# A change to a kernel

A Trainium2 kernel in raw Bass. Each change is traced through the code before it is run; then its result is given, and at the end why.

## The inputs

From the reference program:

~~~python
kernel_name = 'mk_xattn_ffn_d2_seqx_r8_d4b351'
~~~

The reference program's inputs, by name, type and shape:

~~~text
x: float32 [8, 256, 128]
ctx_512: float32 [8, 256, 64]
L0_xattn_Wk: float32 [128, 128]
L0_xattn_bk: float32 [128]
L0_xattn_Wq: float32 [128, 128]
L0_xattn_bq: float32 [128]
L0_xattn_Wv: float32 [128, 128]
L0_xattn_bv: float32 [128]
L0_xattn_Wck: float32 [64, 128]
L0_xattn_bck: float32 [128]
L0_xattn_Wcq: float32 [128, 128]
L0_xattn_bcq: float32 [128]
L0_xattn_Wcv: float32 [64, 128]
L0_xattn_bcv: float32 [128]
L0_xattn_Wp: float32 [128, 128]
L0_xattn_bp: float32 [128]
L0_ffn_W_router: float32 [128, 8]
L0_ffn_b_router: float32 [8]
L0_ffn_W1: float32 [8, 128, 512]
L0_ffn_b1: float32 [8, 512]
L0_ffn_W2: float32 [8, 512, 128]
L0_ffn_b2: float32 [8, 128]
L1_xattn_Wq: float32 [128, 128]
L1_xattn_bq: float32 [128]
L1_xattn_Wk: float32 [64, 128]
L1_xattn_bk: float32 [128]
L1_xattn_Wv: float32 [64, 128]
L1_xattn_bv: float32 [128]
L1_ffn_Wq: float32 [16, 64, 128]
L1_ffn_Wk: float32 [16, 64, 128]
L1_ffn_Wv: float32 [8, 64, 128]
L1_ffn_Ws: float32 [16, 8, 128]
L1_ffn_Wd: float32 [16, 8, 128]
L1_ffn_Wo: float32 [8, 128, 64]
~~~

## The kernel

This version passes the check below. Parts that the changes do not touch are left out, as marked.

~~~python
from contextlib import ExitStack
import concourse.bass as bass
from concourse import mybir
F32 = mybir.dt.float32
F32R = mybir.dt.float32r
BF16 = mybir.dt.bfloat16
I32 = mybir.dt.int32
ALU = mybir.AluOpType
ACT = mybir.ActivationFunctionType
AX = mybir.AxisListType.X
P = 128
MASKED = -1.0e30
# ... lines 13 to 16 left out
def transformer_program(nc, a, out):
    B, T, C = a["x"].shape
    CC = a["ctx_512"].shape[2]
    H = 16
    D = C // H
    NT = T // P
    G = H // 4
    E = a["L0_ffn_W_router"].shape[1]
    F = a["L0_ffn_W1"].shape[2]
    FC = F // P
    HB, DH, _ = a["L1_ffn_Wq"].shape
# ... lines 28 to 30 left out
    assert (C, T, D, DH, NT, HB, E) == (P, 2 * P, 8, 64, 2, 16, 8)
    ctx = ExitStack()
    with ctx:
        def sb(name, shape, dt=F32):
            return ctx.enter_context(nc.sbuf_tensor(name, shape, dt))
        def sem(name):
            return ctx.enter_context(nc.semaphore(name))
        banks = [ctx.enter_context(nc.psum_tensor(f"bank{i}", [P, 512], F32)) for i in range(8)]
        BA, BB = banks[:4], banks[4:]
# ... lines 40 to 43 left out
        ones = sb("ones", [1, P])
        w_stack = sb("w_stack", [P, 4, G, P])
        wv0 = sb("wv0", [P, P])
        wcv0 = sb("wcv0", [CC, P])
        wp0 = sb("wp0", [P, P])
        w_router = sb("w_router", [P, E])
        w1 = sb("w1", [P, E, F])
        w2 = sb("w2", [P, E, FC, P])
        b2 = sb("b2", [E, P])
        wq1 = sb("wq1", [P, P])
        wk1 = sb("wk1", [CC, P])
        wv1 = sb("wv1", [CC, P])
        wqk_t = sb("wqk_t", [P, 2, PR, P])
# ... lines 57 to 63 stand in the diff
        b1_rows = sb("b1_rows", [E * FC, P])
        b1_c = sb("b1_c", [P, E * FC])
        bqk_rows = sb("bqk_rows", [2, P])
        bqk_c = sb("bqk_c", [P, 2])
        rank = sb("rank", [P, E])
        ident_r = sb("ident_r", [P, P], F32R)
        shift_c = sb("shift_c", [P, 1])
        x_f = sb("x_f", [P, NT, C])
        cx_f = sb("cx_f", [P, NT, CC])
        x_a = sb("x_a", [P, NT, C])
        xnT_a = sb("xnT_a", [P, T])
        cxT_a = sb("cxT_a", [CC, T])
        hi_part = sb("hi_part", [P, 4, T])
        qs = sb("qs", [P, 2, G, T], F32R)
        ks = sb("ks", [P, 2, G, T], F32R)
        DV = D + 1
        va = sb("va", [P, 2, NT, H * DV + 32 - DV])
        negmax = sb("negmax", [P, 3 * D + P + 32])
# ... lines 82 to 87 stand in the diff
        lg = sb("lg", [P, NT, E])
        m1 = sb("m1", [P, NT])
        ex = sb("ex", [P, NT, E])
        wr = sb("wr", [P, NT, E])
        wrT = sb("wrT", [E, T])
        top_a = [sb(f"top_a{i}", [P, NT * E]) for i in range(4)] + [sb("top_am", [P, NT])]
        hT = pa[:, 0:4, :].rearrange("p u (c n) -> p u c n", c=2)
        x_mid = sb("x_mid", [P, NT, C])
        p1 = pa[:, 0, :].rearrange("p (t n) -> p t n", t=NT)
        p1T = pa[:, 1, :].rearrange("p (t n) -> p t n", t=NT)
        q1T, k1T = pa[:, 2, 0:T], pa[:, 2, T:2 * T]
        v1 = pa[:, 3, 0:NT * P].rearrange("p (t n) -> p t n", t=NT)
# ... lines 100 to 102 left out
        x_b = sb("x_b", [P, NT, C])
# ... lines 104 to 135 left out
        ln = {s: dict(stat=sb(f"stat_{s}", [P, NT, 6]), mv=sb(f"mv_{s}", [P, NT, 2]), ve=sb(f"ve_{s}", [P, NT]),
                      sq=sb(f"sq_{s}", [P, NT]), half=sb(f"half_{s}", [P, NT]), rstd=sb(f"rstd_{s}", [P, NT]),
                      xn=sb(f"xn_{s}", [P, NT, C]) if s != "f" else None) for s in "abf"}
# ... lines 139 to 141 left out
        bstack = atf[0:1, 0:4 * G * P].rearrange("p (k n) -> p k n", k=4)
        brow_raw = hi_part[0:1, 0:2, :].rearrange("p a n -> p (a n)").rearrange("p (k n) -> p k n", k=4)
        lo_row = hi_part[0:1, 2:4, :].rearrange("p a n -> p (a n)")[:, 0:3 * P].rearrange("p (k n) -> p k n", k=3)
        raw0 = bd[:, 0:4 * P].rearrange("p (k n) -> p k n", k=4)
        rawqk = pb[:, 0:4, :].rearrange("p a n -> p (a n)").rearrange("p (k r n) -> p k r n", k=2, r=PR)
        rawv = pb[:, 4, :].rearrange("p (r n) -> p r n", r=4)
        rawg = pb[:, 5, 0:2 * P].rearrange("p (r n) -> p r n", r=2)
        rawo = pb[:, 6:8, :].rearrange("p a n -> p (a n)").rearrange("p (e s d) -> p e s d", e=E, s=2)
        s_w = sem("s_w")
        s_experts = sem("s_experts")
        s_const = sem("s_const")
        s_fill = sem("s_fill")
# ... lines 154 to 159 stand in the diff
                 "a_b2", "b_xn", "b_xt", "b_xc", "c_qk", "c_qc", "c_s1", "c_m1", "c_e1", "c_pt", "c_pc", "c_o1",
                 "b_g", "b_gc", "b_sg", "b_pvj", "b_pvc", "b_qkp", "b_hi", "b_lo", "b_s", "b_mx", "b_ct", "b_cc",
                 "b_st", "b_ex", "b_vm", "b_pv", "b_at", "b_z", "b_zt", "b_zc", "b_ro", "b_xo", "a_out", "b_x1", "f_xn", "f_xt",
                 "b_mw", "b_pd", "b_pr", "b_bz", "b_md", "b_dm", "b_do", "b_mm", "b_ve", "b_vd", "b_vr", "b_ad", "b_ar0", "b_ar1"]
        S = {n: sem(n) for n in names}
        first_sem = min(s.num for s in S.values())
        assert max(s.num for s in S.values()) - first_sem == len(names) - 1
        seq_sems = range(first_sem, first_sem + len(names))
        with nc.Block() as block:
            loads = [
                (raw0[:, Q0, :], a["L0_xattn_Wq"]), (raw0[:, K0, :], a["L0_xattn_Wk"]),
                (raw0[:, QC, :], a["L0_xattn_Wcq"]), (raw0[0:CC, KC, :], a["L0_xattn_Wck"]),
                (brow_raw[0:1, Q0, :], a["L0_xattn_bq"].unsqueeze(0)), (brow_raw[0:1, K0, :], a["L0_xattn_bk"].unsqueeze(0)),
                (brow_raw[0:1, QC, :], a["L0_xattn_bcq"].unsqueeze(0)), (brow_raw[0:1, KC, :], a["L0_xattn_bck"].unsqueeze(0)),
                (brow[0:1, 0, :], a["L0_xattn_bv"].unsqueeze(0)), (brow[0:1, 1, :], a["L0_xattn_bcv"].unsqueeze(0)),
                (brow[0:1, 2, :], a["L0_xattn_bp"].unsqueeze(0)), (brow[0:1, 3, :], a["L1_xattn_bv"].unsqueeze(0)),
                (brow[0:1, 4, 0:E], a["L0_ffn_b_router"].unsqueeze(0)),
                (b1_rows[:, :], a["L0_ffn_b1"].rearrange("e (c n) -> (e c) n", n=P)),
                (bqk_rows[0:1, :], a["L1_xattn_bq"].unsqueeze(0)), (bqk_rows[1:2, :], a["L1_xattn_bk"].unsqueeze(0)),
                (wv0[:, :], a["L0_xattn_Wv"]), (wcv0[:, :], a["L0_xattn_Wcv"]), (wp0[:, :], a["L0_xattn_Wp"]),
                (w_router[:, :], a["L0_ffn_W_router"]), (b2[:, :], a["L0_ffn_b2"]),
                (wq1[:, :], a["L1_xattn_Wq"]), (wk1[:, :], a["L1_xattn_Wk"]), (wv1[:, :], a["L1_xattn_Wv"]),
# ... lines 182 to 195 left out
            turned_to = [wqk_t[:, k, 4 * i:4 * i + 4, :].rearrange("p r n -> p (r n)") for k in range(2) for i in range(2)]
            turned_to += [wv_t[:, :]] + [wo_t[:, 4 * i:4 * i + 4, :].rearrange("p r n -> p (r n)") for i in range(2)]
# ... lines 198 to 202 left out
            def _(sp):
                for dst, src in loads:
                    sp.dma_start(dst, src).then_inc(s_w, 16)
            @block.gpsimd
            def _(pool):
# ... lines 208 to 210 left out
                nc.gpsimd.memset(ones[:, :], 1.0).then_inc(s_const, 1)
# ... lines 212 to 227 left out
            def _(dve):
# ... lines 229 to 241 left out
                                              brow_raw[:, kind, :].rearrange("p (h d) -> p h d", d=D)).then_inc(s_spread, 1)
                    if kind in (K0, KC):
                        nc.vector.memset(b[:, :, 3 * D:3 * D + 1], 1.0).then_inc(s_spread, 1)
                nc.vector.memset(lo_row[:, 0, :].rearrange("p (j r) -> p j r", r=32)[:, :, 2 * D:3 * D], 1.0).then_inc(s_spread, 1)
                nc.vector.memset(lo_row[:, 1, :].rearrange("p (j r) -> p j r", r=32)[:, :, D:2 * D], 1.0).then_inc(s_spread, 1)
                dve.wait_ge(s_const, N_CONST)
                nc.vector.tensor_copy(ident_b[:, :], ident[:, :]).then_inc(s_spread, 1)
                nc.vector.tensor_copy(ident_r[:, :], ident[:, :]).then_inc(s_spread, 1)
                nc.vector.memset(lo_row[:, 2, :].rearrange("p (j r) -> p j r", r=32)[:, :, 3 * D:3 * D + 1], 1.0).then_inc(s_spread, 1)
                dve.wait_ge(s_turn, 1)
                nc.vector.tensor_copy(bias_c[:, :], banks[0][:, 0:4 * G]).then_inc(s_spread, 1)
                nc.vector.tensor_copy(lo_c[:, :], banks[0][:, 4 * G:4 * G + 2]).then_inc(s_spread, 1)
# ... lines 254 to 259 stand in the diff
                                            lo_c[:, kind % 2:kind % 2 + 1], None, ALU.mult).then_inc(s_spread, 1)
# ... lines 261 to 266 stand in the diff
                    act.dma_start(dst, src).then_inc(s_experts, 16)
                act.wait_ge(s_turn, len(turned_to) + 2)
                nc.scalar.copy(wgate_t[:, :, :].rearrange("p k n -> p (k n)"), banks[1][:, 0:2 * P]).then_inc(s_turnc, 1)
            @block.tensor
            def _(pe):
                pe.wait_ge(s_w, 16 * len(loads))
                pe.wait_ge(s_const, N_CONST)
                pe.wait_ge(s_spread, N_SPREAD)
                for i in range(4 * G):
                    pe.matmul(banks[0][:, i:i + 1], bstack[0:1, i // G, (i % G) * P:(i % G + 1) * P], ones[0:1, 0:1],
# ... lines 277 to 282 stand in the diff
                    for r, src in enumerate(srcs):
                        mm = pe.transpose(banks[1 + n % 7][:, r * P:(r + 1) * P], src, ident[:, :])
                    mm.then_inc(s_turn, 1)
                pe.wait_ge(s_turnc, 1)
# ... lines 287 to 292 stand in the diff
                link(nc.vector.bn_stats(n["stat"][:, t, :], inp[:, t, :]), wait=(t == NT - 1))
            for t in range(NT):
                link(nc.vector.bn_aggr(n["mv"][:, t, :], n["stat"][:, t, :]), wait=(t == NT - 1))
            link(nc.vector.tensor_scalar(n["ve"][:, :], n["mv"][:, :, 1], EPS, None, ALU.add))
            link(nc.vector.tensor_scalar(n["rstd"][:, :].bitcast(I32), n["ve"][:, :].bitcast(I32), -0.5, float(RSQRT_MAGIC),
                                         ALU.mult, ALU.add))
        def norm_root(link, s):
            n = ln[s]
            ve, sq, half, rstd = n["ve"], n["sq"], n["half"], n["rstd"]
            for step in range(3):
                link(nc.vector.tensor_tensor(sq[:, :], rstd[:, :], rstd[:, :], ALU.mult))
                link(nc.vector.scalar_tensor_tensor(half[:, :], sq[:, :], -0.5, ve[:, :], ALU.mult, ALU.mult))
                link(nc.vector.scalar_tensor_tensor(rstd[:, :], half[:, :], 1.5, rstd[:, :], ALU.add, ALU.mult))
# ... lines 306 to 311 left out
        def top2_vector(link, vals, n, bufs):
            f1, f2, ta, tb = [b[:, 0:n * E].rearrange("p (n e) -> p n e", e=E) for b in bufs[:4]]
            v, m = vals.rearrange("p (n e) -> p n e", e=E), bufs[4][:, 0:n]
            def wide(s):
                return s.unsqueeze(2).broadcast_to([P, n, E])
            ranks = rank[:, :].unsqueeze(1).broadcast_to([P, n, E])
            for f, src in ((f1, v), (f2, ta)):
                link(nc.vector.tensor_reduce(m, src, AX, ALU.max))
                link(nc.vector.tensor_tensor(tb, src, wide(m), ALU.is_ge))
                link(nc.vector.tensor_tensor(tb, tb, ranks, ALU.mult))
                link(nc.vector.tensor_reduce(m, tb, AX, ALU.max))
                link(nc.vector.tensor_tensor(f, tb, wide(m), ALU.is_equal))
                if f is f1:
                    link(nc.vector.scalar_tensor_tensor(ta, f, MASKED, v, ALU.mult, ALU.add))
            link(nc.vector.tensor_tensor(f1, f1, f2, ALU.add))
        MAXS = [(CROSS, qt, j, gp) for qt in range(NT) for gp in range(2) for j in range(4)]
# ... lines 328 to 334 left out
        HEADS_OUT = [(0, CROSS), (1, CROSS), (0, SELF), (1, SELF), (2, CROSS), (3, CROSS), (2, SELF), (3, SELF)]
# ... lines 336 to 344 left out
        RUNS = {"a_max": 2, "a_score": 7, "a_expert": 4, "b_score": 2}
        HOLD = {
            "a_stack": 1.0, "a_values": 1.29, "a_max": (3.44, 7.52, 2.92, 10.2), "a_shift": 3,
            "a_score": (1.92, 2.01), "a_lastpv": 2.07, "a_heads": 4.0, "a_project": 1.88, "a_norm2": 4.26,
            "a_norm2_apply": 1.04, "a_router": 6.19, "a_expert": (4, 4.01), "a_b2": 12, "c_norm": 3.31,
            "f_norm": 0.77, "f_load": 0, "c_norm_apply": 1.29, "c_qkv": 3.77, "f_norm_apply": 1, "c_max": 1.57, "c_turn": 1.62,
# ... lines 351 to 356 left out
        STEPS_A = [("a_stack", u) for u in range(8)] + [("a_values", 0)]
        STEPS_A += [("a_max", m) for m in range(NBLK)] + [("a_shift", 0)]
        STEPS_A += [("a_score", n) for n in range(2 * PER_J)] + [("a_lastpv", 0), ("a_heads", 0), ("a_project", 0)]
        STEPS_A += [("f_load", 0), ("a_norm2", 0), ("a_norm2_apply", 0), ("a_router", 0)]
        STEPS_A += [("a_expert", e) for e in range(E)] + [("a_b2", 0)]
        STEPS_A += [("c_norm", 0), ("f_norm", 0), ("c_norm_apply", 0), ("c_qkv", 0), ("f_norm_apply", 0),
# ... lines 363 to 379 left out
        def sequences(steps, seq_f, seq_a, seq_b):
            taken = {"f": seq_f, "a": seq_a, "c": seq_a, "b": seq_b}
            steps = [(name, i) for name, i in steps if taken[name[0]] is not None]
            with nc.Block(no_gpsimd_drain=True) as block:
                @block.sync
                def _(sp):
                    if seq_f is not None:
                        sp.dma_start(cx_f[:, :, :], ctx_tiles[:, bass.ds(seq_f * NT, NT), :]).then_inc(S["f_in"], 16)
                    def f_load(_):
                        if seq_a is not None:
                            sp.wait_ge(S["a_x1"], 1)
                        sp.dma_start(x_f[:, :, :], x_tiles[:, bass.ds(seq_f * NT, NT), :]).then_inc(S["f_in"], 16)
# ... lines 392 to 440 left out
                    def b_out(_):
                        sp.wait_ge(S["b_xo"], NT)
                        sp.dma_start(out_tiles[:, bass.ds(seq_b * NT, NT), :], x_b[:, :, :]).then_inc(S["a_out"], 16)
                        sp.wait_ge(S["a_out"], 16)
                    own = dict(f_load=f_load, b_gates=b_gates, b_split=b_split, b_top2=b_top2, b_max=b_max, b_mix=b_mix,
                               b_attend=b_attend, b_weigh=b_weigh, b_out=b_out)
                    for name, i in steps:
                        if name in own:
                            own[name](i)
                @block.tensor
                def _(pe):
                    def turn_tokens(bank, src, done):
# ... lines 453 to 460 stand in the diff
                    def f_norm_apply(_):
                        pe.wait_ge(S["f_in"], 32)
                        if seq_a is not None:
                            pe.wait_ge(S["c_qc"], 3)
                        for t in range(NT):
                            pe.transpose(BA[2][0:CC, T + t * P:T + (t + 1) * P], cx_f[:, t, :], ident[:, :])
                        pe.wait_ge(S["f_xn"], 1)
                        turn_tokens(BA[2], xn_a, S["f_xt"])
                    def a_stack(u):
                        kind = KINDS[u // 2]
                        if u >= 4:
                            pe.wait_ge(S["a_split"], 2 * (u - 4) + 2)
                        for c in range(2):
                            g = 2 * (u % 2) + c
                            rows, rhs = (CC, cxT_a) if kind == KC else (P, xnT_a)
                            mm = pe.matmul(BA[u % 4][:, c * T:(c + 1) * T], w_stack[0:rows, kind, g, :], rhs[:, :],
                                           start=True, stop=True)
                        mm.then_inc(S["a_pj"], 1)
                    def a_values(_):
                        pe.wait_ge(S["a_split"], 10)
                        for sc in range(2):
# ... lines 482 to 489 stand in the diff
                        if m == 0:
                            pe.wait_ge(S["a_split"], 16)
                            pe.wait_ge(S["a_vc"], 1)
                        else:
                            pe.wait_ge(S["a_mx"], 4 * m)
                        strips = [slice(32 * j, 32 * j + 32) for j in range(4)]
                        if gp is None:
                            for g in range(4):
                                for j in range(4):
                                    pe.matmul(BA[j][:, g * P:(g + 1) * P], qs[strips[j], sc, g, 0:P], ks[strips[j], sc, g, 0:P],
                                              start=(g == 0), stop=True, skip_group_check=True)
                            for j in range(4):
                                add_mask(BA[j][:, :].rearrange("p (g k) -> p g k", g=4), mask_qk, 4).then_inc(S["a_s"], 1)
                            return
                        for c in range(2):
                            g = 2 * gp + c
                            for j in range(4):
                                mm = pe.matmul(BA[j][:, c * T:(c + 1) * T], qs[strips[j], sc, g, qt * P:(qt + 1) * P],
                                               ks[strips[j], sc, g, :], start=(c == 0), stop=True, skip_group_check=True)
                                if c == 1 and sc == CROSS:
                                    mm.then_inc(S["a_s"], 1)
                        if sc == SELF:
# ... lines 512 to 514 left out
                    def a_shift(_):
                        pe.wait_ge(S["a_mx"], NS)
                        for m in range(4):
                            qt, sc = m // 2, m % 2
                            for g in range(G):
                                i = (qt * 2 + sc) * G + g
                                mm = pe.transpose(BA[m][:, g * P:(g + 1) * P], negmax[:, i:i + P], ident[:, :])
                            mm.then_inc(S["a_ct"], 1)
                    def values(n):
                        j, sc = HEADS_OUT[n]
                        bank, pair, i = BA[2 + n % 2], j // 2, j % 2
                        pe.wait_ge(S["a_ex"], 2 * PER_J * pair + (8 if sc == CROSS else 2 * PER_J))
                        if n >= 2:
                            pe.wait_ge(S["a_ot"], n - 1)
                        for kt in range(NT):
                            for g in range(G):
                                h = 4 * g + j
                                dst = bank[32 * g:32 * g + 32, 0:T]
                                if sc == CROSS:
# ... lines 534 to 536 left out
                                else:
                                    rhs = pa[:, tile_at(pair, 6, i), g * P:(g + 1) * P]
                                    dst = bank[32 * g:32 * g + 32, P:T]
                                mm = pe.matmul(dst, va[:, sc, kt, h * DV:h * DV + 32], rhs, start=(kt == 0),
                                               stop=(sc == SELF or kt == 1), skip_group_check=True)
                        mm.then_inc(S["a_pv"], 1)
                    def a_score(n):
# ... lines 544 to 565 left out
                        else:
                            for g in range(G):
# ... lines 568 to 575 left out
                        values(6)
                        values(7)
                    def a_heads(_):
                        pe.wait_ge(S["a_ot"], 8)
                        for m in range(4):
                            qt, sc = m // 2, m % 2
                            for j in range(4):
                                mm = pe.transpose(BA[m][:, j * P:(j + 1) * P], oT[sc][:, j, qt * P:(qt + 1) * P], ident[:, :])
                            mm.then_inc(S["a_tr"], 1)
                    def a_project(_):
                        pe.wait_ge(S["a_y"], 2)
                        turn_tokens(BA[0], y, S["a_yt"])
# ... lines 588 to 595 stand in the diff
                        turn_tokens(BA[2], xn_a, S["a_xt"])
                    def hidden(u):
                        e, fp = u // 2, u % 2
                        if u >= 2:
                            pe.wait_ge(S["a_ha"], u - 1)
                        for c in range(2):
                            f = (2 * fp + c) * P
                            mm = pe.matmul(BA[u % 2][:, c * T:(c + 1) * T], w1[:, e, f:f + P], xnT_a[:, :],
                                           start=True, stop=True)
                        mm.then_inc(S["a_h"], 1)
                    def a_router(_):
# ... lines 607 to 614 stand in the diff
                        hidden(0)
                        hidden(1)
                    def a_expert(e):
                        if e + 1 < E:
                            hidden(2 * e + 2)
                            hidden(2 * e + 3)
                        pe.wait_ge(S["a_ha"], 2 * e + 2)
                        if e == 1:
                            pe.wait_ge(S["a_lgc"], 1)
                        if e >= 2:
                            pe.wait_ge(S["a_acc"], e - 1)
                        for t in range(NT):
# ... lines 627 to 635 left out
                            mm = pe.transpose(BA[0][0:E, t * P:(t + 1) * P], wr[:, t, :], ident[:, :])
                        mm.then_inc(S["a_wt"], 1)
                        pe.wait_ge(S["a_wtc"], 1)
                        for t in range(NT):
                            mm = pe.matmul(BA[1][:, t * P:(t + 1) * P], wrT[:, t * P:(t + 1) * P], b2[:, :], start=True, stop=True)
                        mm.then_inc(S["a_b2"], 1)
                    def c_norm_apply(_):
                        pe.wait_ge(S["a_xn"], 2)
                        turn_tokens(BA[0], xn_a, S["a_xt"])
                    def c_qkv(_):
                        pe.wait_ge(S["a_xc"], 2)
                        pe.matmul(BA[1][:, 0:T], wq1[:, :], xnT_a[:, :], start=True, stop=True)
# ... lines 648 to 655 stand in the diff
                        for t in range(NT):
                            mm = pe.matmul(BA[3][:, t * T:(t + 1) * T], q1T[:, t * P:(t + 1) * P], k1T[:, :], start=True, stop=True)
                        mm.then_inc(S["c_s1"], 1)
                    def c_turn(_):
                        pe.wait_ge(S["c_e1"], 2)
                        for kt in range(NT):
                            for qt in range(NT):
                                mm = pe.transpose(BA[0][:, kt * T + qt * P:kt * T + (qt + 1) * P], p1[:, qt, kt * P:(kt + 1) * P],
                                                  ident[:, :])
                        mm.then_inc(S["c_pt"], 1)
                    def c_out(_):
                        pe.wait_ge(S["c_pc"], 1)
# ... lines 668 to 676 left out
                    def b_gates(_):
                        pe.wait_ge(S["b_xc"], 1)
                        for t in range(NT):
                            mm = pe.matmul(BB[3][:, t * T:(t + 1) * T], xnT_b[:, t * P:(t + 1) * P],
                                           wgate_t[:, :, :].rearrange("p k n -> p (k n)"), start=True, stop=True)
# ... lines 682 to 713 left out
                    def b_score(pr):
# ... lines 715 to 725 left out
                        for i in range(2):
                            c = 64 * i + 2 * pr + i
                            pe.matmul(BB[i][:, :].rearrange("p (k q) -> p k q", k=NT),
                                      ident_r[halves[i], c:c + 1].broadcast_to([64, P]),
                                      cT[halves[i], :].unsqueeze(1).broadcast_to([64, NT, T]), start=False, stop=True,
# ... lines 731 to 782 left out
                    own = dict(f_norm_apply=f_norm_apply, a_stack=a_stack, a_values=a_values, a_max=a_max, a_shift=a_shift,
                               a_score=a_score, a_lastpv=a_lastpv, a_heads=a_heads, a_project=a_project, a_norm2_apply=a_norm2_apply,
# ... lines 785 to 788 left out
                    for name, i in steps:
                        if name in own:
                            own[name](i)
                @block.scalar
                def _(act):
                    def f_norm_apply(_):
                        act.wait_ge(S["f_xt"], 1)
                        nc.scalar.copy(xnT_a[:, :], BA[2][:, 0:T])
                        nc.scalar.copy(cxT_a[:, :], BA[2][0:CC, T:2 * T])
                    def a_stack(u):
                        act.wait_ge(S["a_pj"], u + 1)
                        kind = KINDS[u // 2]
                        for c in range(2):
                            n, k = 2 * u + c, kind * G + 2 * (u % 2) + c
# ... lines 803 to 807 left out
                    def a_values(_):
                        act.wait_ge(S["a_vp"], 1)
                        nc.scalar.copy(va[:, :, :, 0:H * DV].rearrange("p s t (h d) -> p (s t) h d", d=DV)[:, :, :, 0:D],
                                       BA[0][:, :].rearrange("p (a h d) -> p a h d", a=4, d=D)).then_inc(S["a_vc"], 1)
                    def a_score(n):
# ... lines 813 to 817 left out
                    def a_project(_):
                        act.wait_ge(S["a_yt"], 1)
                        nc.scalar.copy(yT[:, :], BA[0][:, 0:T]).then_inc(S["a_yc"], 1)
                    def a_norm2_apply(_):
                        act.wait_ge(S["a_xt"], 1)
                        nc.scalar.copy(xnT_a[:, :], BA[2][:, 0:T]).then_inc(S["a_xc"], 1)
# ... lines 824 to 841 left out
                    def c_norm_apply(_):
                        act.wait_ge(S["a_xt"], 2)
                        nc.scalar.copy(xnT_a[:, :], BA[0][:, 0:T]).then_inc(S["a_xc"], 1)
                    def c_qkv(_):
# ... lines 846 to 849 left out
                        nc.scalar.copy(v1[:, :, :].rearrange("p t n -> p (t n)"), BA[2][:, 0:2 * P]).then_inc(S["c_qc"], 1)
# ... lines 851 to 855 left out
                    def c_turn(_):
                        act.wait_ge(S["c_pt"], 1)
                        nc.scalar.copy(p1T[:, :, :].rearrange("p t n -> p (t n)"), BA[0][:, :]).then_inc(S["c_pc"], 1)
                    def b_norm_apply(_):
                        act.wait_ge(S["b_xt"], 1)
                        nc.scalar.copy(xnT_b[:, :], BB[2][:, 0:T]).then_inc(S["b_xc"], 1)
                    def b_gates(_):
                        for t in range(NT):
                            act.wait_ge(S["b_pvj"], t + 1)
                            nc.scalar.copy(pvs[:, t, :], BB[t][:, :]).then_inc(S["b_pvc"], 1)
                        act.wait_ge(S["b_gc"], 1)
                        nc.scalar.activation(eg[:, :, :], gates[:, 0, :, :], ACT.Exp, scale=-1.0).then_inc(S["b_sg"], 1)
                    def b_split(u):
                        act.wait_ge(S["b_qkp"], u + 1)
                        r = 2 * (u % 4)
                        nc.scalar.copy(qk_hi[:, u // 4, r:r + 2, :].rearrange("p r n -> p (r n)"),
# ... lines 872 to 878 left out
                    def b_mix(half):
                        for t in range(NT):
                            act.wait_ge(S["b_mm"], NT * half + t + 1)
                            nc.scalar.copy(vb[:, t, 8 * half:8 * half + 8, 0:DH],
                                           BB[2 + t][:, :].rearrange("p (g d) -> p g d", d=DH)).then_inc(S["b_ve"], 1)
                    def b_gather(half):
                        act.wait_ge(S["b_z"], half + 1)
                        nc.scalar.copy(zT[:, :, 64 * half:64 * half + 64].rearrange("p e (g s) -> p g s e", s=T8),
                                       BB[half][:, :].rearrange("p (g s e) -> p g s e", s=T8, e=E)).then_inc(S["b_zc"], 1)
                    own = dict(f_norm_apply=f_norm_apply, a_stack=a_stack, a_values=a_values, a_score=a_score, a_project=a_project,
# ... lines 889 to 891 left out
                    for name, i in steps:
                        if name in own:
                            own[name](i)
                @block.gpsimd
                def _(pool):
# ... lines 897 to 902 left out
                    own = dict(b_gates=b_gates, b_mix=b_mix)
                    for name, i in steps:
                        if name in own:
                            own[name](i)
                @block.vector
                def _(dve):
                    chain = [0]
                    def link(ins, wait=True):
                        chain[0] += 1
                        ins.then_inc(S["v_link"], 1)
                        if wait:
                            dve.wait_ge(S["v_link"], chain[0])
                    def halves(bank):
                        return bank[:, 0:T].rearrange("p (t n) -> p t n", t=NT)
                    def f_norm(_):
                        dve.wait_ge(S["f_in"], 32)
                        norm_stats(link, x_f, "f")
                        norm_root(link, "f")
                    def f_norm_apply(_):
                        if seq_a is not None:
                            dve.wait_ge(S["a_xt"], 2)
                        norm_apply(x_f, "f", S["f_xn"])
                    def a_stack(u):
                        kind = KINDS[u // 2]
                        dve.wait_ge(S["a_mh"], 2 * u + 2)
                        for c in range(2):
                            n, g = 2 * u + c, 2 * (u % 2) + c
                            stack = qs if kind in (Q0, QC) else ks
                            nc.vector.scalar_tensor_tensor(stack[:, kind // 2, g, :], BA[u % 4][:, c * T:(c + 1) * T],
                                                           bias_c[:, kind * G + g:kind * G + g + 1], hi_part[:, n % 4, :],
                                                           ALU.add, ALU.subtract).then_inc(S["a_split"], 1)
                    def a_max(m):
                        for n in range(4 * m, 4 * m + 4):
                            sc, qt, j, gp = MAXS[n]
                            dve.wait_ge(S["a_s"], n + 1)
                            g0, ng = (0, 4) if gp is None else (2 * gp, 2)
# ... lines 939 to 944 stand in the diff
                            dve.wait_ge(S["a_ct"], m + 1)
                            dst = qs[:, sc, :, qt * P:(qt + 1) * P]
                            nc.vector.scalar_tensor_tensor(dst, BA[m][:, :].rearrange("p (g q) -> p g q", g=G), shift_c[:, 0:1],
                                                           dst.bitcast(F32), ALU.mult, ALU.add).then_inc(S["a_qs"], 1)
                    def outputs(n):
                        j, sc = HEADS_OUT[n]
                        dve.wait_ge(S["a_pv"], n + 1)
                        nc.vector.tensor_copy(oT[sc][:, j, :], BA[2 + n % 2][:, 0:T]).then_inc(S["a_ot"], 1)
                    def a_score(n):
                        if n in OUT_AT:
                            outputs(OUT_AT[n])
                    def a_lastpv(_):
                        outputs(6)
                        outputs(7)
                    def a_heads(_):
                        for qt in range(NT):
                            dve.wait_ge(S["a_tr"], 2 * qt + 2)
                            heads = [BA[2 * qt + sc][:, :].rearrange("p (h r) -> p h r", r=32) for sc in range(2)]
                            for sc in range(2):
                                link(nc.vector.reciprocal(recA[:, sc, :], heads[sc][:, :, D]), wait=(sc == 1))
                            for sc in range(2):
                                link(nc.vector.tensor_tensor(
                                    yh[:, sc, :].rearrange("p (g j d) -> p j g d", g=G, j=4),
                                    heads[sc][:, :, 0:D].rearrange("p (j g) d -> p j g d", j=4),
                                    recA[:, sc, :].rearrange("p (j g) -> p j g", j=4).unsqueeze(3).broadcast_to([P, 4, G, D]),
                                    ALU.mult), wait=(sc == 1))
                            nc.vector.tensor_tensor(y[:, qt, :], yh[:, 0, :], yh[:, 1, :], ALU.add).then_inc(S["a_y"], 1)
                            dve.wait_ge(S["a_y"], qt + 1)
                    def a_project(_):
                        dve.wait_ge(S["a_o"], 1)
                        nc.vector.tensor_tensor(x_a[:, :, :], x_f[:, :, :], halves(BA[1]), ALU.add).then_inc(S["a_x1"], 1)
                    def a_norm2(_):
                        dve.wait_ge(S["a_x1"], 1)
                        norm_stats(link, x_a, "a")
                        norm_root(link, "a")
                    def a_norm2_apply(_):
                        norm_apply(x_a, "a", S["a_xn"])
# ... lines 982 to 988 stand in the diff
                                                ALU.subtract).then_inc(S["a_lx"], 1)
                        top2_vector(link, lgf, NT, top_a)
                        dve.wait_ge(S["a_lx"], 2)
                        link(nc.vector.tensor_tensor(ex[:, :, :], ex[:, :, :], top_a[0][:, :].rearrange("p (t e) -> p t e", e=E), ALU.mult))
                        link(nc.vector.tensor_reduce(m1[:, :], ex[:, :, :], AX, ALU.add))
                        link(nc.vector.reciprocal(m1[:, :], m1[:, :]))
                        nc.vector.tensor_tensor(wr[:, :, :], ex[:, :, :], m1[:, :].unsqueeze(2).broadcast_to([P, NT, E]),
                                                ALU.mult).then_inc(S["a_w"], 1)
                        dve.wait_ge(S["a_w"], 1)
                    def accumulate(e):
                        dve.wait_ge(S["a_yp"], e + 1)
                        if e >= 1:
                            dve.wait_ge(S["a_acc"], e)
                        for t in range(NT):
                            ins = nc.vector.scalar_tensor_tensor(x_a[:, t, :], BA[2 + e % 2][:, t * P:(t + 1) * P],
                                                                 wr[:, t, e:e + 1], x_a[:, t, :], ALU.mult, ALU.add)
# ... lines 1005 to 1008 left out
                    def a_b2(_):
                        accumulate(E - 1)
                        dve.wait_ge(S["a_wt"], 1)
                        nc.vector.tensor_copy(wrT[:, :], BA[0][0:E, 0:T]).then_inc(S["a_wtc"], 1)
                        dve.wait_ge(S["a_b2"], 1)
                        dve.wait_ge(S["a_acc"], E)
                        link(nc.vector.tensor_tensor(x_a[:, :, :], x_a[:, :, :], halves(BA[1]), ALU.add))
                    def c_norm(_):
                        norm_stats(link, x_a, "a")
                        norm_root(link, "a")
                    def c_norm_apply(_):
                        norm_apply(x_a, "a", S["a_xn"])
                    def c_max(_):
# ... lines 1022 to 1027 stand in the diff
                        dve.wait_ge(S["c_o1"], 1)
                        if seq_b is not None:
                            dve.wait_ge(S["b_x1"], 1)
                        for t in range(NT):
                            nc.vector.scalar_tensor_tensor(x_mid[:, t, :], BA[1][:, t * P:(t + 1) * P], rr1[:, t:t + 1],
                                                           x_a[:, t, :], ALU.mult, ALU.add)
                    def b_norm(_):
                        norm_stats(link, x_mid, "b")
                        norm_root(link, "b")
                    def b_norm_apply(_):
                        norm_apply(x_mid, "b", S["b_xn"])
                        nc.vector.tensor_copy(x_b[:, :, :], x_mid[:, :, :]).then_inc(S["b_x1"], 1)
                    def b_gates(_):
# ... lines 1041 to 1061 left out
                    def b_top2(_):
                        dve.wait_ge(S["b_gc"], 1)
                        top2_vector(link, gates[:, :, :, :].rearrange("p k t n -> p (k t n)"), 2 * NT * HB, top_b)
                        dve.wait_ge(S["b_sg"], 1)
                        link(nc.vector.tensor_scalar(eg[:, :, :], eg[:, :, :], 1.0, None, ALU.add))
                        link(nc.vector.reciprocal(eg[:, :, :], eg[:, :, :]))
                        nc.vector.tensor_tensor(mix[:, :, :].rearrange("p t (e h) -> p t h e", e=E),
                                                eg[:, :, :].rearrange("p t (h e) -> p t h e", e=E),
                                                chosen[:, 0].rearrange("p t (h e) -> p t h e", e=E), ALU.mult).then_inc(S["b_mw"], 1)
                    def b_attend(hg):
                        for qt in range(NT):
                            heads = BB[2 + qt][:, 0:4 * (DH + 1)].rearrange("p (h d) -> p h d", d=DH + 1)
                            rec = recB[:, qt, 4 * hg:4 * hg + 4]
                            dve.wait_ge(S["b_pv"], 2 * hg + qt + 1)
                            link(nc.vector.reciprocal(rec, heads[:, :, DH]))
                            nc.vector.tensor_tensor(at[:, qt, 4 * hg:4 * hg + 4, :], heads[:, :, 0:DH],
                                                    rec.unsqueeze(2).broadcast_to([P, 4, DH]), ALU.mult).then_inc(S["b_at"], 1)
                    def b_out(_):
                        for t in range(NT):
                            dve.wait_ge(S["b_ro"], t + 1)
# ... lines 1082 to 1088 stand in the diff
                               b_top2=b_top2, b_attend=b_attend, b_out=b_out)
                    for name, i in steps:
                        if name in own:
                            own[name](i)
            nc.all_engine_barrier(sems_to_clear=seq_sems)
        order = interleave(STEPS_A, STEPS_B)
        sequences(order, 0, None, None)
        sequences(order, 1, 0, None)
        with nc.Fori(0, B - 2) as b:
            sequences(order, b + 2, b + 1, b)
        sequences(order, None, B - 1, B - 2)
        sequences(order, None, None, B - 1)
_INS = ['x', 'ctx_512', 'L0_xattn_Wk', 'L0_xattn_bk', 'L0_xattn_Wq', 'L0_xattn_bq', 'L0_xattn_Wv', 'L0_xattn_bv',
# ... lines 1102 to 1120 left out
~~~

## The check

Each version is built for the chip and then run in the instruction-level simulator with its race detector on. The run must end, and the outputs must be finite and agree with the reference within bounds. A version can fail by a data race, a semaphore race, a deadlock, NaN or inf, wrong values, a read of memory that it has not written, or a refusal by the build. The simulator fills memory that was never written with NaN and refuses most reads of bytes that still belong to an earlier tile.

## Change 1, to the kernel above

~~~diff
--- before.py
+++ after.py
@@ -57,7 +57,10 @@
         wv_t = sb("wv_t", [P, E * DH])
         wgate_t = sb("wgate_t", [P, 2, HB * E])
         wo_t = sb("wo_t", [P, E, P])
-        brow = sb("brow", [1, 5, P])
+        bias_p = sb("bias_p", [P, P])
+        bias_v1 = sb("bias_v1", [P, P])
+        bias_rt = sb("bias_rt", [P, E])
+        bsum_c = sb("bsum_c", [P, 1])
         bias_c = sb("bias_c", [P, 4 * G])
         lo_c = sb("lo_c", [P, 2])
         lo_bias = sb("lo_bias", [P, 4 * G])
@@ -82,6 +85,7 @@
         NPA = 9
         pa = sb("pa", [P, NPA, 512])
         oT = [hi_part, sb("oT_cross", [P, 4, T])]
+        brow = oT[1][0:1, 0:3, :].rearrange("p a n -> p (a n)")[:, 0:5 * P].rearrange("p (k n) -> p k n", k=5)
         recA = sb("recA", [P, 2, H])
         yh = sb("yh", [P, 2, C])
         yT = sb("yT", [P, T])
@@ -154,6 +158,7 @@
         s_spread = sem("s_spread")
         s_turn = sem("s_turn")
         s_turnc = sem("s_turnc")
+        s_bias = sem("s_bias")
         names = ["v_link", "f_in", "a_xn", "a_xt", "a_xc", "a_pj", "a_mh", "a_split", "a_vp", "a_vc", "a_s",
                  "a_mx", "a_ct", "a_qs", "a_st", "a_ex", "a_pv", "a_ot", "a_tr", "a_y", "a_yt", "a_yc", "a_o",
                  "a_x1", "a_lg", "a_lgc", "a_lx", "a_w", "a_h", "a_ha", "a_yp", "a_acc", "a_wt", "a_wtc",
@@ -254,6 +259,7 @@
                 nc.vector.tensor_copy(shift_c[:, :], banks[0][:, 4 * G + 2:4 * G + 3]).then_inc(s_spread, 1)
                 nc.vector.tensor_copy(b1_c[:, :], banks[0][:, 32:32 + E * FC]).then_inc(s_spread, 1)
                 nc.vector.tensor_copy(bqk_c[:, :], banks[0][:, 96:98]).then_inc(s_spread, 1)
+                nc.vector.tensor_copy(bsum_c[:, :], banks[0][:, 4 * G + 3:4 * G + 4]).then_inc(s_bias, 1)
                 dve.wait_ge(s_spread, N_SPREAD + 5)
                 for kind in range(4):
                     nc.vector.tensor_scalar(lo_bias[:, kind * G:(kind + 1) * G], bias_c[:, kind * G:(kind + 1) * G],
@@ -261,6 +267,10 @@
                 for n, dst in enumerate(turned_to):
                     dve.wait_ge(s_turn, n + 2)
                     nc.vector.tensor_copy(dst, banks[1 + n % 7][:, :]).then_inc(s_turnc, 1)
+                dve.wait_ge(s_turn, len(turned_to) + 3)
+                nc.vector.tensor_copy(bias_p[:, :], banks[2][:, 0:P]).then_inc(s_bias, 1)
+                nc.vector.tensor_copy(bias_v1[:, :], banks[2][:, P:2 * P]).then_inc(s_bias, 1)
+                nc.vector.tensor_copy(bias_rt[:, :], banks[2][:, 2 * P:2 * P + E]).then_inc(s_bias, 1)
             @block.scalar
             def _(act):
                 for dst, src in expert_loads:
@@ -277,6 +287,8 @@
                               start=True, stop=True)
                 for i in range(3):
                     pe.matmul(banks[0][:, 4 * G + i:4 * G + i + 1], lo_row[0:1, i, :], ones[0:1, 0:1], start=True, stop=True)
+                for i in range(2):
+                    pe.matmul(banks[0][:, 4 * G + 3:4 * G + 4], brow[0:1, i, :], ones[0:1, 0:1], start=(i == 0), stop=(i == 1))
                 pe.transpose(banks[0][:, 32:32 + E * FC], b1_rows[:, :], ident[0:E * FC, 0:E * FC])
                 pe.transpose(banks[0][:, 96:98], bqk_rows[:, :], ident[0:2, 0:2]).then_inc(s_turn, 1)
                 for n, srcs in enumerate(turned_from):
@@ -287,6 +299,12 @@
                 for r in range(2):
                     mm = pe.transpose(banks[1][:, r * P:(r + 1) * P], rawg[:, r, :], ident[:, :])
                 mm.then_inc(s_turn, 1)
+                pe.wait_ge(s_turnc, 2)
+                pe.wait_ge(s_bias, 1)
+                pe.matmul(banks[2][:, 0:P], bsum_c[:, 0:1].broadcast_to([P, P]), wp0[:, :], start=True, stop=False)
+                pe.matmul(banks[2][:, 0:P], ones[0:1, :], brow[0:1, 2, :], start=False, stop=True)
+                pe.matmul(banks[2][:, P:2 * P], ones[0:1, :], brow[0:1, 3, :], start=True, stop=True)
+                pe.matmul(banks[2][:, 2 * P:2 * P + E], ones[0:1, :], brow[0:1, 4, 0:E], start=True, stop=True).then_inc(s_turn, 1)
         def norm_stats(link, inp, s):
             n = ln[s]
             for t in range(NT):
@@ -453,8 +471,6 @@
                         for t in range(NT):
                             mm = pe.transpose(bank[:, t * P:(t + 1) * P], src[:, t, :], ident[:, :])
                         mm.then_inc(done, 1)
-                    def add_row(dst, row):
-                        return pe.matmul(dst, ones[0:1, :], row, start=False, stop=True)
                     def add_mask(dst, mask, n):
                         return pe.matmul(dst, ident_b[:, :], mask[:, :].unsqueeze(1).broadcast_to([P, n, P]),
                                          start=False, stop=True, skip_group_check=True)
@@ -482,8 +498,7 @@
                             for t in range(NT):
                                 lhs, rhs = (xnT_a[:, t * P:(t + 1) * P], wv0) if sc == SELF else (cxT_a[:, t * P:(t + 1) * P], wcv0)
                                 dst = BA[0][:, (2 * sc + t) * P:(2 * sc + t + 1) * P]
-                                pe.matmul(dst, lhs, rhs[:, :], start=True, stop=False)
-                                mm = add_row(dst, brow[0:1, sc, :])
+                                mm = pe.matmul(dst, lhs, rhs[:, :], start=True, stop=True)
                         mm.then_inc(S["a_vp"], 1)
                     def a_max(m):
                         sc, qt, _, gp = MAXS[4 * m]
@@ -588,8 +603,7 @@
                         pe.wait_ge(S["a_yc"], 1)
                         for t in range(NT):
                             dst = BA[1][:, t * P:(t + 1) * P]
-                            pe.matmul(dst, yT[:, t * P:(t + 1) * P], wp0[:, :], start=True, stop=False)
-                            mm = add_row(dst, brow[0:1, 2, :])
+                            mm = pe.matmul(dst, yT[:, t * P:(t + 1) * P], wp0[:, :], start=True, stop=True)
                         mm.then_inc(S["a_o"], 1)
                     def a_norm2_apply(_):
                         pe.wait_ge(S["a_xn"], 1)
@@ -607,8 +621,7 @@
                         pe.wait_ge(S["a_xc"], 1)
                         for t in range(NT):
                             dst = BA[3][:, t * E:(t + 1) * E]
-                            pe.matmul(dst, xnT_a[:, t * P:(t + 1) * P], w_router[:, :], start=True, stop=False)
-                            mm = add_row(dst, brow[0:1, 4, 0:E])
+                            mm = pe.matmul(dst, xnT_a[:, t * P:(t + 1) * P], w_router[:, :], start=True, stop=True)
                         mm.then_inc(S["a_lg"], 1)
                         pe.wait_ge(S["a_x1"], 1)
                         pe.wait_ge(s_experts, 32)
@@ -648,8 +661,7 @@
                         pe.matmul(BA[1][:, T:2 * T], wk1[:, :], cxT_a[:, :], start=True, stop=True).then_inc(S["c_qk"], 1)
                         for t in range(NT):
                             dst = BA[2][:, t * P:(t + 1) * P]
-                            pe.matmul(dst, cxT_a[:, t * P:(t + 1) * P], wv1[:, :], start=True, stop=False)
-                            mm = add_row(dst, brow[0:1, 3, :])
+                            mm = pe.matmul(dst, cxT_a[:, t * P:(t + 1) * P], wv1[:, :], start=True, stop=True)
                         mm.then_inc(S["c_qk"], 1)
                     def c_max(_):
                         pe.wait_ge(S["c_qc"], 2)
@@ -939,6 +951,9 @@
                             i = 3 * D + 32 * j + (qt * 2 + sc) * G + g0
                             nc.vector.tensor_reduce(negmax[:, i:i + ng], BA[j][:, :].rearrange("p (g k) -> p g k", g=ng),
                                                     AX, ALU.max, negate=True).then_inc(S["a_mx"], 1)
+                    def a_values(_):
+                        link(nc.vector.tensor_tensor(x_f[:, :, :], x_f[:, :, :],
+                                                     bias_p[:, :].unsqueeze(1).broadcast_to([P, NT, C]), ALU.add))
                     def a_shift(_):
                         for m in range(4):
                             qt, sc = m // 2, m % 2
@@ -982,7 +997,8 @@
                     def a_router(_):
                         dve.wait_ge(S["a_lg"], 1)
                         lgf = lg[:, :, :].rearrange("p t e -> p (t e)")
-                        nc.vector.tensor_copy(lgf, BA[3][:, 0:NT * E]).then_inc(S["a_lgc"], 1)
+                        nc.vector.tensor_tensor(lg[:, :, :], BA[3][:, 0:NT * E].rearrange("p (t e) -> p t e", e=E),
+                                                bias_rt[:, :].unsqueeze(1).broadcast_to([P, NT, E]), ALU.add).then_inc(S["a_lgc"], 1)
                         dve.wait_ge(S["a_lgc"], 1)
                         link(nc.vector.tensor_reduce(m1[:, :], lg[:, :, :], AX, ALU.max))
                         nc.vector.tensor_tensor(ex[:, :, :], lg[:, :, :], m1[:, :].unsqueeze(2).broadcast_to([P, NT, E]),
@@ -1022,6 +1038,8 @@
                         dve.wait_ge(S["c_s1"], 1)
                         nc.vector.tensor_reduce(nm1[:, :], BA[3][:, :].rearrange("p (t k) -> p t k", t=NT), AX, ALU.max,
                                                 negate=True).then_inc(S["c_m1"], 1)
+                        link(nc.vector.tensor_tensor(x_a[:, :, :], x_a[:, :, :],
+                                                     bias_v1[:, :].unsqueeze(1).broadcast_to([P, NT, C]), ALU.add))
                     def c_out(_):
                         dve.wait_ge(S["c_e1"], 2)
                         link(nc.vector.reciprocal(rr1[:, :], rs1[:, :]))
@@ -1082,7 +1100,7 @@
                             if t == 0:
                                 dve.wait_ge(S["b_x1"], 1)
                             nc.vector.tensor_tensor(x_b[:, t, :], x_b[:, t, :], BB[2 + t][:, 0:P], ALU.add).then_inc(S["b_xo"], 1)
-                    own = dict(f_norm=f_norm, f_norm_apply=f_norm_apply, a_stack=a_stack, a_max=a_max, a_shift=a_shift, a_score=a_score,
+                    own = dict(f_norm=f_norm, f_norm_apply=f_norm_apply, a_stack=a_stack, a_values=a_values, a_max=a_max, a_shift=a_shift, a_score=a_score,
                                a_lastpv=a_lastpv, a_heads=a_heads, a_project=a_project, a_norm2=a_norm2, a_norm2_apply=a_norm2_apply, a_router=a_router,
                                a_expert=a_expert, a_b2=a_b2, c_norm=c_norm, c_norm_apply=c_norm_apply, c_max=c_max, c_out=c_out,
                                b_norm=b_norm, b_norm_apply=b_norm_apply, b_gates=b_gates, b_split=b_split, b_max=b_max, b_shift=b_shift,
~~~

### Trace

1. Hunks in order.
 - `brow` as its own buffer goes. `bias_p` [128,128], `bias_v1` [128,128], `bias_rt` [128,8] and `bsum_c` [128,1] arrive.
 - `brow` becomes a view of partition 0 of `oT[1]`.
 - Semaphore `s_bias` is added ahead of `names`.
 - Setup on `dve`: copy of `banks[0]` column 19 to `bsum_c`, and three tail copies out of `banks[2]` after `s_turn` 10.
 - Setup on `pe`: two matmuls into `banks[0]` column 19. A tail waits on `s_turnc` 2 and `s_bias` 1, then issues four matmuls into `banks[2]`.
 - `add_row` goes; `a_values`, `a_project`, `a_router` and `c_qkv` use single matmuls.
 - Vector `a_values` adds `bias_p` to `x_f`; `a_router` adds `bias_rt`; `c_max` adds `bias_v1` to `x_a`; `own` gains `a_values`.

2. Space and the view. The new buffers cost 512+512+32+4 = 1060 bytes per partition, and the old `brow` gave 2560 back, so space shrinks. The view takes 3*256 = 768 floats, keeps 640 and splits them 5 by 128, inside the 1024 floats of `oT_cross`. The five loads write it, and `pe.wait_ge(s_w, 16 * len(loads))` stands ahead of every read. All reads are now in the setup block, before `outputs` writes `oT`. Whether a left-out setup line also touches `oT_cross` is not printed.

3. Semaphore range. `s_bias` is created before `S`, so the contiguity assert over `names` is unaffected.

4. Column 19. `4 * G + 3` is 19; bias columns are 0..15, `lo_row` columns 16..18, transposes 32 onward. Pass i=0 has start, i=1 has stop, giving bv + bcv. The Trainium skill's PSUM page says `first_mm` clears bits over the bank without clearing data, so finished columns survive, and no start falls between the two passes. The following transpose increments `s_turn` to 1, and matmuls complete in program order, so the `bsum_c` copy after `dve.wait_ge(s_turn, 1)` is ordered. It increments `s_bias`, so `N_SPREAD + 5` still counts `bias_c`, `lo_c`, `shift_c`, `b1_c`, `bqk_c`: five. Closed.

5. Counts on `s_turn`. `turned_to` has 4 + 1 + 2 = 7 entries. After the first group `s_turn` is 1; after n=0..6 it is 8; the `rawg` transposes make 9; the new last matmul makes 10. ACT waits for `len(turned_to) + 2` = 9, and the vector tail for 10. Both are reachable. No cycle: the PE tail needs `s_turnc` 2, which the DVE loop delivers before DVE waits for 10.

6. Bank 2 reuse. Transpose group n=1 writes `banks[1 + 1 % 7]` = `banks[2]`, all 512 columns. DVE reads it with `nc.vector.tensor_copy(dst, banks[1 + n % 7][:, :]).then_inc(s_turnc, 1)`. The PE tail writes `banks[2][:, 0:P]` after `pe.wait_ge(s_turnc, 2)`. Does value 2 prove that DVE copy n=1 is complete?
 Incrementers of `s_turnc`: DVE copies n=0..6, one each; and ACT, `nc.scalar.copy(wgate_t..., banks[1][:, 0:2 * P]).then_inc(s_turnc, 1)`, after `s_turn` 9.
 First path: DVE n=0 makes 1, DVE n=1 makes 2; the bank is free.
 Second path: DVE n=0 makes 1. PE passes `pe.wait_ge(s_turnc, 1)`, transposes `rawg`, `s_turn` becomes 9. ACT copies and makes `s_turnc` 2. DVE n=1 may still be reading `banks[2]`. Nothing makes ACT follow DVE n=1: its wait is on `s_turn` 9, which depends on DVE only through n=0.

7. Could the other wait close it? `pe.wait_ge(s_bias, 1)` is met by the `bsum_c` copy, which precedes the whole `turned_to` loop on DVE. It shows nothing about n=1. The earlier `pe.wait_ge(s_turnc, 1)` was safe, because ACT's increment could only come after that wait had passed; value 1 had to be DVE n=0. Value 2 lacks that property. The wait can be met by two different sets of increments, and the engines run unsynchronised. The suspicion stands. Its consequence would be a matmul writing a bank that VectorE reads.

8. Tail matmuls otherwise. `bsum_c` broadcast [128,128] against `wp0` gives (bv+bcv) times Wp in every row; the ones row adds bp; start then stop in columns 0:128. The two later groups start after that one ended. Columns 128:256 and 256:264 lie in the same 2 KiB bank. DVE copies match these ranges. SBUF operands, PSUM output: legal.

9. Algebra. The attention outputs are divided by their own sum of weights, so the self and cross value biases pass through as constants, and `y` sums the two halves: adding (bv+bcv)·Wp+bp to `x_f` matches. `c_out` scales by `rr1`, so `bias_v1` on `x_a` matches too.

10. `x_f` order. It is normalised by the `f` steps of the preceding sequence call, behind `all_engine_barrier`. The new `a_values` update precedes `a_project`'s read, with `link` waiting. The next `f_load` waits for `a_x1`. Closed.

11. `x_a` order. `c_norm_apply` reads it for normalisation before `c_max` updates it, with `link` waiting before `c_out`. `a_router` adds `bias_rt` over [128,2,8], with PSUM as one input only. The removed row matmuls carried no waits; the increments moved onto the remaining `mm`. Closed.

12. Weighing. Arithmetic, shapes, space and step ordering hold up. The fault is the setup wait for `s_turnc` 2, where increments from DVE and ACT are mutually unordered. It exists whatever the actual timing, though the usual timing may let DVE n=1 arrive first and leave values correct. A race detector would object to the ambiguous wait itself; a bank conflict on `banks[2]` is the next possible label. The forecast is a semaphore race.

Verdict before the run: it fails with a semaphore race (chance of passing: 8 in 100).

### Result

The version failed with a semaphore race.

~~~text
SemaphoreRace: Activation (I-186) increments semaphore 106:s_turnc from 7 to 8 and is not ordered after PE (I-247)'s wait for it >= 2, which can be met by DVE (I-166) (incremented it to 2) and also by this update: on hardware the wait may pass after either.
~~~

## Trying a fix

Steps 6 and 7 already found it: PE (I-247) is the tail's wait for 2, DVE (I-166) copy n=1, Activation (I-186) the `wgate_t` copy, here from 7 to 8. Waiting for 2 before the `rawg` transposes orders ACT's increment after the wait.

~~~diff
--- before.py
+++ after.py
@@ -296,9 +296,8 @@
                         mm = pe.transpose(banks[1 + n % 7][:, r * P:(r + 1) * P], src, ident[:, :])
                     mm.then_inc(s_turn, 1)
-                pe.wait_ge(s_turnc, 1)
+                pe.wait_ge(s_turnc, 2)
                 for r in range(2):
                     mm = pe.transpose(banks[1][:, r * P:(r + 1) * P], rawg[:, r, :], ident[:, :])
                 mm.then_inc(s_turn, 1)
-                pe.wait_ge(s_turnc, 2)
                 pe.wait_ge(s_bias, 1)
                 pe.matmul(banks[2][:, 0:P], bsum_c[:, 0:1].broadcast_to([P, P]), wp0[:, :], start=True, stop=False)
~~~

ACT can add to `s_turnc` only after `s_turn` 9, now behind the wait, so 2 must mean DVE copies n=0 and n=1; later DVE copies follow those. Banks 1 and 2 are both free. No cycle arises: PE has already raised `s_turn` to 8. A fault hidden behind setup remains possible, such as a left-out use of `oT_cross` or the later bias additions, but the printed order supports a pass. Chance of passing: 87 in 100.

The patched version passed the check.

The run confirms that the check accepts the moved wait; the patched version was not run on a chip. The patch cures the fault: ACT's copy now depends on PE having passed the wait, so 2 can mean only the first two vector copies. The change is kept whole. It gives up the possible overlap of the `rawg` transposes with vector copy n=1.

## Why change 1 failed

For a wait for at least a count, an increment that it did not count is safe when ordered after the wait or after the increments that it counted. The message reports that ACT's increment is not ordered after the wait, and the printed code does not order it after both counted increments: it follows vector copy n=0 but not copy n=1. Before the change the lower count was protected on both sides: ACT's increment came after the wait, and the later vector copies after the first.

A chip could be harmed (not run): if ACT supplies the second count, PE writes `banks[2]` while VectorE may still be reading it. The Trainium skill's PSUM page says that such an overlap raises `PSUM_COLLISION` and returns wrong data; `wqk_t` could also receive tail sums.

The trace in hindsight. Step 6 decided it by listing both incrementers of `s_turnc` and building the order in which ACT supplies the second count; step 7 ruled out `s_bias` and showed that the older wait for 1 was safe because ACT's increment followed it. Step 12 is loose where it calls the increments from DVE and ACT mutually unordered: vector copy n=0 does precede ACT's, and the later ones are not ordered with it.

Step 2 left open whether an unprinted setup line touches `oT_cross`; the patched version, which keeps that view, passed, so the check found no such conflict. The pass also agrees with steps 8 to 11, though no run tested them alone. Step 12's bank conflict is a consequence of the same wait, not a separate fault, and the patched version does not have it.

To carry over. When a change adds a wait on an existing semaphore, list every engine that increments it and check that each increment which the wait does not count is ordered after the wait or after the increments that it counts. An older wait for a lower count may be safe only because the other increment depends on it.
